# A change to a kernel

A Trainium2 kernel in raw Bass. Each change is traced through the code before it is run; then its result is given, and at the end why.

## The inputs

From the reference program:

~~~python
kernel_name = 'mk_gps_d1_gnn_r32_877eb1'
~~~

The reference program's inputs, by name, type and shape:

~~~text
x: float32 [625, 768]
src: int32 [10625]
dst: int32 [10625]
L0_gnn_W1s: float32 [768, 768]
L0_gnn_b1s: float32 [768]
L0_gnn_W1d: float32 [768, 768]
L0_gnn_b1d: float32 [768]
L0_gnn_attn1: float32 [8, 96]
L0_gnn_ln1_w: float32 [768]
L0_gnn_ln1_b: float32 [768]
L0_gnn_Wos: float32 [768, 768]
L0_gnn_bos: float32 [768]
L0_gnn_Wod: float32 [768, 768]
L0_gnn_bod: float32 [768]
L0_gnn_attno: float32 [1, 768]
L0_gnn_lno_w: float32 [768]
L0_gnn_lno_b: float32 [768]
L0_mix_qkv_w: float32 [2304, 768]
L0_mix_qkv_b: float32 [2304]
L0_mix_proj_w: float32 [768, 768]
L0_mix_proj_b: float32 [768]
L0_mix_proj_mat: float32 [256, 64]
L0_ffn_gate_weight: float32 [8, 768]
L0_ffn_gate_bias: float32 [8]
L0_ffn_w1: float32 [8, 512, 768]
L0_ffn_w2: float32 [8, 768, 512]
L0_ffn_w3: float32 [8, 512, 768]
L0_ffn_sw1: float32 [512, 768]
L0_ffn_sw2: float32 [768, 512]
L0_ffn_sw3: float32 [512, 768]
~~~

## The kernel

This version passes the check below. Parts that the changes do not touch are left out, as marked.

~~~python
from contextlib import ExitStack
import concourse.bass as bass
from concourse import mybir
ACT = mybir.ActivationFunctionType
ALU = mybir.AluOpType
AX = mybir.AxisListType
F32 = mybir.dt.float32
F32R = mybir.dt.float32r
F16 = mybir.dt.float16
I32 = mybir.dt.int32
N = 625
P = 125
T = N // P
D = 768
KC = D // 128
HALF = D // 2
TP = 626
EDGES = 10625
ET = EDGES // P
G = 5
NG = ET // G
HEADS1 = 8
DX = D + HEADS1
# ... lines 24 to 27 left out
INTER = 512
# ... lines 29 to 32 left out
PIECE = 1536
def build(nc, x, src, dst, W1s, b1s, W1d, b1d, attn1, ln1_w, ln1_b, Wos, bos, Wod, bod, attno, lno_w,
          lno_b, qkv_wT, qk_bcols, v_brow, proj_wT, proj_b, proj_matT, gate_wT, gate_bias, moe_w, out):
    ctx = ExitStack()
    with ctx:
        def sem(name):
            return ctx.enter_context(nc.semaphore(name))
        def sb(name, shape, dt, stack=ctx):
            return stack.enter_context(nc.sbuf_tensor(name, shape, dt))
        def zone(tensors):
            with ExitStack() as here:
                return [sb(name, shape, dt, here) for name, shape, dt in tensors]
# ... lines 45 to 49 left out
        HL = [HEADS1, 1]
        dense_logits = [dram(f"dense_logits{l}", (N * N, HL[l])) for l in range(2)]
        ident = sb("ident", [128, 128], F32)
# ... lines 53 to 61 left out
        stats = sb("stats", [P, T, 2, 6], F32)
        mv = sb("mv", [P, T, 2], F32)
        std = sb("std", [P, T], F32)
        rstd = sb("rstd", [P, T], F32)
        eps_ln = sb("eps_ln", [128, 1], F32)
        mxv = sb("mxv", [P, T, HEADS1], F32)
        den = sb("den", [P, T, HEADS1], F32)
        rden = sb("rden", [P, T, HEADS1], F32)
# ... lines 70 to 72 left out
        gate_s = sb("gate_s", [P, T, 8], F32)
# ... lines 74 to 79 left out
        gate_w_hi = sb("gate_w_hi", [128, KC, 8], F32R)
        gate_w_lo = sb("gate_w_lo", [128, KC, 8], F32R)
        ones_row = sb("ones_row", [1, P], F32)
        counts, rows = zone([("counts", [P, T, N], F32), ("rows", [P, 4, D], F32)])
        (hid,) = zone([("hid", [128, 2, IC, TP], F32R)])
        sb("zone_d", [128, T * N + 4 * D], F32)
        fs = sb("fs", [P, T, DX], F32)
# ... lines 87 to 89 left out
        x2 = xt[0:P, :].rearrange("p (t d) -> p t d", t=T)
        (at,) = zone([("at", [128, 2, KC, TP], F32R)])
# ... lines 92 to 94 left out
        dl1 = zone([("dl_a", [P, N * 8], F32), ("dl_b", [P, N * 8], F32), ("de_a", [P, 8, N], F32),
# ... lines 96 to 103 left out
        _, mix_w, mix_out, pmt, v_row, mix_qp = zone([
            ("under_ring", [P, 2 * G * DX], F32), ("mix_w", [128, 2, KC, 3 * 128], F32),
            ("mix_out", [P, T, MH, MD + 1], F32), ("pmt", [128, MF], F32), ("v_row", [1, D], F32),
            ("mix_qp", [128, 2, 2, N], F32)])
        _, wraw9, wp8, wp9 = zone([
            ("under_ring2", [P, 2 * G * DX], F32), ("wraw9", [128, KC, HALF], F32),
            ("wp8", [128, 2, KC, HALF], F32R), ("wp9", [128, 2, KC, HALF], F32R)])
        wp, wraw = [wp0, wp1] * 4 + [wp8, wp9], [wraw0, wraw1] * 4 + [wraw8, wraw9]
# ... lines 112 to 121 stand in the diff
        sb("zone_c", [128, 6 * 6 * INTER + 3 * PIECE + 2 * TP - T * D], F32)
        b1 = sb("b1", [P, T, D], F32)
        ps = ctx.enter_context(nc.psum_tensor("ps", [128, 8, 512], F32))
# ... lines 125 to 128 left out
        ln_var, ln_std, ln_done = sem("ln_var"), sem("ln_std"), sem("ln_done")
        tr_full, tr_hi, tr_lo, xt_copied = sem("tr_full"), sem("tr_hi"), sem("tr_lo"), sem("xt_copied")
        raw_loaded = [sem(f"raw_loaded{i}") for i in range(2)]
        w_hi, w_lo = sem("w_hi"), sem("w_lo")
        mm_full, mm_used = sem("mm_full"), sem("mm_used")
        tables_written = sem("tables_written")
        pool_turn = sem("pool_turn")
        neg_ready, filled = sem("neg_ready"), sem("filled")
        gathered = [[sem(f"gathered{l}_{j}") for j in range(G)] for l in range(2)]
        ext_ready, z_ready, relu_ready = sem("ext_ready"), sem("z_ready"), sem("relu_ready")
# ... lines 139 to 145 stand in the diff
        pt_full = [sem(f"pt_full{l}") for l in range(2)]
# ... lines 147 to 152 stand in the diff
        mixw_loaded = [sem(f"mixw_loaded{i}") for i in range(2)]
# ... lines 154 to 160 stand in the diff
        e_hi, e_lo = sem("e_hi"), sem("e_lo")
        up_full, silu_done, hid_f, hid_hi, hid_lo = (sem(n) for n in
            ("up_full", "silu_done", "hid_f", "hid_hi", "hid_lo"))
        down_full, down_used = sem("down_full"), sem("down_used")
# ... lines 165 to 177 stand in the diff
        def _(sp):
            sp.dma_start(b1[:, :, :], x.rearrange("(t p) d -> p t d", p=P)).then_inc(x_loaded, 16)
            sp.dma_start(src_i[:, :], src.rearrange("(p t) -> p t", p=P)).then_inc(idx_loaded, 16)
            sp.dma_start(dst_i[:, :], dst.rearrange("(p t) -> p t", p=P)).then_inc(idx_loaded, 16)
            def load_rows(slot, v, name):
                sp.dma_start(rows[:, slot, :], row(v)).then_inc(rows_loaded[name], 16)
            def load_half(q):
# ... lines 185 to 187 left out
                sp.dma_start(wraw[q][:, :, :], w.rearrange("(k p) n -> p k n", p=128)
                             [:, :, h * HALF:(h + 1) * HALF]).then_inc(raw_loaded[q % 2], 16)
# ... lines 190 to 195 left out
            sp.dma_start(gate_b[:, :], gate_bias.rearrange("(a d) -> a d", a=1).to_broadcast([P, 8])).then_inc(small_loaded, 16)
            sp.dma_start(gate_w_raw[:, :, :], gate_wT.rearrange("(k p) n -> p k n", p=128)).then_inc(small_loaded, 16)
            def fill(l, cs):
                for c in cs:
                    sp.dma_start(cell_rows[l][c].rearrange("p (h s) -> p h s", s=N),
                                 neg[:, :].unsqueeze(1).to_broadcast([P, HL[l], N])).then_inc(filled, 16)
# ... lines 202 to 207 left out
            def store_tables(l):
                sp.wait_ge(mm_used, 20 * l + 10)
                if l == 0:
                    sp.wait_ge(ext_ready, T)
                sp.dma_start(table_src[l].rearrange("(t p) d -> p t d", p=P), fs[:, :, 0:WL[l]]).then_inc(tables_written, 16)
                sp.wait_ge(mm_used, 20 * l + 20)
                if l == 0:
                    sp.wait_ge(ext_ready, 2 * T)
# ... lines 216 to 229 stand in the diff
            load_logits(0)
            load_rows(2, attno, 'attn2')
            sp.wait_ge(ln_done, 2)
            load_rows(0, bos, 'gat2')
            load_rows(1, bod, 'gat2')
            for q in range(4, 8):
                if q == 4:
                    sp.wait_ge(out_ready[0], T)
# ... lines 238 to 247 left out
            for r in range(KC):
                if r >= 2:
                    sp.wait_ge(mix_full, mix_count("v", r - 2, 0))
                for s in range(3):
                    sp.dma_start(mix_w[:, r % 2, :, s * 128:(s + 1) * 128], qkv_pairs[r][:, :, s, :]).then_inc(mixw_loaded[r % 2], 16)
# ... lines 253 to 267 stand in the diff
                load_piece(0, q)
            with sp.Fori(1, EXPERTS) as e:
                for q in range(6):
                    sp.wait_ge(e_lo, 6 * e + q - 2)
                    load_piece(e, q)
            sp.wait_ge(down_used, EXPERTS * 10)
            sp.dma_start(out.rearrange("(t p) d -> p t d", p=P), x2).then_inc(out_stored, 16)
            sp.wait_ge(out_stored, 16)
        @block.gpsimd
        def _(pool):
            pool.memset(ident[:, :], 0.0).then_inc(const_ready, 1)
# ... lines 279 to 281 left out
            pool.iota(iota_i[:, :], pattern=[[1, TP]], base=0, channel_multiplier=0).then_inc(const_ready, 1)
            pool.memset(eps_ln[:, :], LN_EPS).then_inc(const_ready, 1)
            pool.memset(neg[:, :], NEG).then_inc(neg_ready, 1)
            def edges(l):
# ... lines 286 to 295 left out
                def scatter(j):
                    pool.indirect_dma_start(
                        out=dense_logits[l], out_offset=bass.IndirectOffsetOnAxis(ap=idx_cur[:, j, 2:3], axis=0),
                        in_=logits[:, j, 0:HL[l]], in_offset=None).then_inc(scattered[l], 16)
# ... lines 300 to 322 left out
        def _(act):
            ticks = [0]
            def after(ins):
# ... lines 326 to 334 stand in the diff
                    a = 4 + 2 * (u % 2)
                    act.wait_ge(tr_full, u + 1)
                    act.copy(at[:, 0, k, 0:4 * P], ps[:, a, 0:4 * P])
                    act.copy(at[:, 0, k, 4 * P:N], ps[:, a + 1, 0:P]).then_inc(tr_hi, 1)
            def weights_hi(qs):
                for q in qs:
# ... lines 341 to 343 left out
                    act.copy(wp[q][:, 0, :, :], wraw[q][:, :, :]).then_inc(w_hi, 1)
# ... lines 345 to 349 left out
            def relu(t, j):
                act.wait_ge(z_ready, t + 1)
                act.activation(ring_s[:, j, 0:D], ring_s[:, j, 0:D], ACT.Relu, scale=0.8).then_inc(relu_ready, 1)
# ... lines 353 to 357 left out
            act.wait_ge(hot_used, ET)
            for c in range(T):
                act.copy(counts[:, c, 0:512], ps[0:P, c, :])
# ... lines 361 to 394 stand in the diff
            transposed_hi(1)
            weights_hi([6, 7])
            act.wait_ge(edge_done[1], 1)
            act.wait_ge(tables_written, 64)
            def features(o, src):
                after(act.activation(o, src, ACT.Relu, scale=1.0 / 16))
                return act.activation(o, o, ACT.Copy, bias=1e-3)
            for n, (kind, r, h, i) in enumerate(MIX_STEPS):
                act.wait_ge(mix_full, n + 1)
                b, m = mix_bank(n), r % 2
                if kind in ("q", "k"):
                    which, dstt = (0, mix_qt) if kind == "q" else (1, mix_kt)
                    c0, c1 = MIX_COLS[i]
                    last = act.activation(dstt[:, m, c0:c1], ps[:, b, 0:c1 - c0], ACT.Identity,
                                          bias=qk_bias[:, which * KC + r:which * KC + r + 1])
# ... lines 410 to 416 left out
                elif kind == "qp":
                    c0, c1 = MIX_COLS[i % 2]
                    last = features(mix_qp[:, h, i // 2, c0:c1], ps[:, b, 0:c1 - c0])
                elif kind == "kv":
                    last = act.copy(mix_kv[:, h, :, :], ps[:, b, 0:2 * (MD + 1)].rearrange("p (m d) -> p m d", m=2))
                else:
                    last = act.copy(mix_out[:, :, 2 * r + h, :], ps[0:P, b, 0:T * (MD + 1)].rearrange("p (t d) -> p t d", t=T))
                last.then_inc(mix_used, 1)
# ... lines 425 to 438 stand in the diff
                    act.wait_ge(eraw_loaded[q % 3], 32 * e + 16 * (q // 3 + 1))
                    m, h = q // 2, q % 2
                    act.copy(we[:, 2 * m, h * PIECE:(h + 1) * PIECE], eraw[:, q % 3, :]).then_inc(e_hi, 1)
            def expert(e, first):
# ... lines 443 to 448 left out
                for j in range(IC):
# ... lines 450 to 454 left out
                    act.activation(silu[:, j % 2, 314:TP], ps[:, a + 1, 0:312], ACT.Silu).then_inc(silu_done, 1)
                    act.wait_ge(hid_f, IC * e + j + 1)
                    act.copy(hid[:, 0, j, :], silu[:, j % 2, :]).then_inc(hid_hi, 1)
# ... lines 458 to 461 left out
        def _(dve):
            ticks = [0]
            def after(ins):
# ... lines 465 to 471 stand in the diff
                after(last)
                for t in range(T):
                    last = dve.bn_aggr(mv[:, t, :], stats[:, t, :, :].rearrange("p a b -> p (a b)"))
# ... lines 475 to 493 stand in the diff
                for k in range(KC):
                    u = n * TR + k
                    a = 4 + 2 * (u % 2)
                    dve.wait_ge(tr_hi, u + 1)
                    if n == 0:
                        dve.tensor_copy(xt_v[:, k, 0:4 * P], ps[:, a, 0:4 * P])
                        dve.tensor_copy(xt_v[:, k, 4 * P:N], ps[:, a + 1, 0:P])
                    dve.tensor_tensor(at[:, 1, k, 0:4 * P], ps[:, a, 0:4 * P], at[:, 0, k, 0:4 * P].bitcast(F32), ALU.subtract)
                    dve.tensor_tensor(at[:, 1, k, 4 * P:N], ps[:, a + 1, 0:P], at[:, 0, k, 4 * P:N].bitcast(F32),
                                      ALU.subtract).then_inc(tr_lo, 1)
            def weights_lo(qs):
                for q in qs:
                    dve.wait_ge(w_hi, q + 1)
                    dve.tensor_tensor(wp[q][:, 1, :, :], wraw[q][:, :, :], wp[q][:, 0, :, :].bitcast(F32),
                                      ALU.subtract).then_inc(w_lo, 1)
            def products_out(q, dest, bias_row, name, attention=False, tiles=range(T)):
                h = q % 2
                dve.wait_ge(rows_loaded[name], 48 if name == "gat1" else 32 if name == "gat2" else 16)
                for t in tiles:
                    u = 5 * q + t
                    dve.wait_ge(mm_full, u + 1)
                    dve.tensor_tensor(dest[:, t, h * HALF:(h + 1) * HALF], ps[0:P, u % 4, 0:HALF],
                                      rows[:, bias_row, h * HALF:(h + 1) * HALF], ALU.add).then_inc(mm_used, 1)
                    if attention:
                        dve.wait_ge(mm_used, u + 1)
                        DH = D // HEADS1
                        for a in range(4 * h, 4 * h + 4):
                            part = slice(a * DH, (a + 1) * DH)
# ... lines 522 to 551 left out
            def edges_first():
                DH = D // HEADS1
                dve.wait_ge(prep_done, 1)
                def head(i, j, first):
# ... lines 556 to 565 left out
                    dve.tensor_tensor(ring_s[:, j, :], ring_s[:, j, :], ring_d[:, j, :], ALU.add).then_inc(z_ready, 1)
                def tail(t, j):
                    dve.wait_ge(relu_ready, t + 1)
                    for h in range(HEADS1):
                        part = slice(h * DH, (h + 1) * DH)
# ... lines 571 to 583 left out
            def edges_second():
# ... lines 585 to 587 left out
                def tile(i, j, first, base):
# ... lines 589 to 596 left out
                    dve.tensor_tensor(z, z, ring_d[:, j, 0:D], ALU.add).then_inc(step, 1)
                    dve.wait_ge(step, n + 1)
                    dve.scalar_tensor_tensor(out=z, in0=z, scalar=0.2, in1=z, op0=ALU.mult, op1=ALU.max).then_inc(step, 1)
# ... lines 600 to 608 left out
                def divide():
                    dve.wait_ge(mix_used, len(MIX_STEPS))
                    dve.reciprocal(mix_rden[:, :, :], mix_out[:, :, :, MD]).then_inc(mixr_done, 1)
# ... lines 612 to 617 left out
                for n in range(3 * G):
# ... lines 619 to 625 left out
                    if n > DIV_AT + TR_AT + 1:
                        u = n - DIV_AT - TR_AT - 2
                        products_out(8 + u // T, x2, 3, "proj", tiles=(u % T,))
                for u in range(3 * G - DIV_AT - TR_AT - 2, 2 * T):
# ... lines 630 to 678 stand in the diff
            dense(0, b1)
            dve.wait_ge(rows_loaded["ln1"], 32)
            layer_norm(1, b1, b1, wb=True)
            weights_lo([4, 5])
            transposed_lo(1)
            products_out(4, fs, 0, "gat2")
            weights_lo([6])
            products_out(5, fs, 0, "gat2")
            weights_lo([7])
            products_out(6, fd_stage, 1, "gat2")
# ... lines 689 to 710 stand in the diff
            after(dve.tensor_scalar(gate_s[:, :, :], gate_s[:, :, :], 1.0, None, ALU.add))
            after(dve.reciprocal(gate_s[:, :, :], gate_s[:, :, :]))
            after(dve.tensor_tensor(gate_k[:, :, :], gate_s[:, :, :], gate_b[:, :].unsqueeze(1).to_broadcast([P, T, 8]), ALU.add))
            pairs = gate_k[:, :, :].rearrange("p t (g e) -> p t g e", e=2)
            after(dve.tensor_tensor(gate_g[:, :, :], pairs[:, :, :, 0], pairs[:, :, :, 1], ALU.add))
            def ranks(score, n):
                after(dve.memset(gate_r[:, :, 0:n], 0.0))
# ... lines 718 to 726 left out
            after(dve.tensor_scalar(gate_t[:, :, 0:4], gate_r[:, :, 0:4], 2.0, -BIG, ALU.is_ge, ALU.mult))
            gt2 = gate_t[:, :, 0:4].unsqueeze(3).to_broadcast([P, T, 4, 2])
            after(dve.tensor_tensor(pairs, pairs, gt2, ALU.add))
            ranks(gate_k, 8)
            after(dve.tensor_scalar(gate_t[:, :, :], gate_r[:, :, :], 2.0, None, ALU.is_lt))
            after(dve.tensor_tensor(gate_s[:, :, :], gate_s[:, :, :], gate_t[:, :, :], ALU.mult))
            after(dve.tensor_reduce(gate_g[:, :, 0:1].rearrange("p t a -> p (t a)"), gate_s[:, :, :], AX.X, ALU.add))
# ... lines 734 to 746 stand in the diff
                    w = cw[:, t, slice(e, e + 1) if isinstance(e, int) else bass.ds(e, 1)]
                    dve.wait_ge(down_full, 10 * e + u + 1)
                    if u > 0:
                        dve.wait_ge(down_used, 10 * e + u)
                    dve.scalar_tensor_tensor(out=x2[:, t, h * HALF:(h + 1) * HALF], in0=ps[0:P, u % 8, 0:HALF], scalar=w,
                                             in1=x2[:, t, h * HALF:(h + 1) * HALF], op0=ALU.mult, op1=ALU.add).then_inc(down_used, 1)
            def hidden(e, first):
                for j in range(IC):
                    a = 4 * (j % 2) + 2
                    dve.wait_ge(silu_done, IC * e + j + 1)
                    dve.tensor_tensor(silu[:, j % 2, 0:314], silu[:, j % 2, 0:314], ps[:, a, 0:314], ALU.mult)
                    dve.tensor_tensor(silu[:, j % 2, 314:TP], silu[:, j % 2, 314:TP], ps[:, a + 1, 0:312], ALU.mult).then_inc(hid_f, 1)
# ... lines 759 to 765 stand in the diff
                down_out(e - 1)
                split_lo(e, (4, 5))
# ... lines 768 to 770 left out
        def _(pe):
            def mm3(o, lt, r, start, stop):
                pe.matmul(o, lt(0), r(0), start=start, stop=False)
                pe.matmul(o, lt(0), r(1), start=False, stop=False)
                return pe.matmul(o, lt(1), r(0), start=False, stop=stop)
            def transposes(n, srct):
                for k in range(KC):
                    u = n * TR + k
                    a = 4 + 2 * (u % 2)
                    if u >= 2:
                        pe.wait_ge(tr_lo, u - 1)
                    for t in range(T):
                        o = ps[:, a, t * P:(t + 1) * P] if t < 4 else ps[:, a + 1, 0:P]
                        last = pe.transpose(o, srct[:, t, k * 128:(k + 1) * 128], ident[0:P, 0:P])
                    last.then_inc(tr_full, 1)
            def products(q):
                pe.wait_ge(w_lo, q + 1)
                for t in range(T):
                    u = 5 * q + t
                    if u >= 4:
                        pe.wait_ge(mm_used, u - 3)
# ... lines 792 to 797 left out
            pe.wait_ge(ln_done, 1)
            transposes(0, b1)
            pe.wait_ge(tr_lo, TR)
            for q in range(4):
                products(q)
            pe.wait_ge(mm_used, 20)
# ... lines 804 to 815 left out
                count(j, False)
            with pe.Fori(1, NG) as i:
# ... lines 818 to 850 stand in the diff
            pe.wait_ge(ln_done, 2)
            transposes(1, b1)
            pe.wait_ge(tr_lo, 2 * TR)
            for q in range(4, 8):
                products(q)
            pe.wait_ge(mm_used, 40)
# ... lines 857 to 860 left out
            for n, (kind, r, h, i) in enumerate(MIX_STEPS):
# ... lines 862 to 897 left out
                else:
                    emptied("qp", r, h)
                    emptied("kv", r, h)
                    for t in range(T):
                        for f in range(2):
                            last = pe.matmul(ps[0:P, b, t * (MD + 1):(t + 1) * (MD + 1)], mix_qp[:, h, f, t * P:(t + 1) * P],
# ... lines 904 to 906 left out
            transposes(2, b1)
            pe.wait_ge(tr_lo, 3 * TR)
            for q in (8, 9):
# ... lines 910 to 925 stand in the diff
                pe.wait_ge(e_lo, 6 * e + 4)
                for j in range(IC):
                    if j >= 2:
# ... lines 929 to 934 stand in the diff
                            for k in range(KC):
                                last = mm3(o, lambda s: w13[m][s][:, k, j * 128:(j + 1) * 128],
                                           lambda s: at[:, s, k, a:b_], k == 0, k == KC - 1)
                    last.then_inc(up_full, 1)
                pe.wait_ge(e_lo, 6 * e + 6)
# ... lines 940 to 965 left out
MIX_STEPS = mixer_steps()
# ... lines 967 to 969 left out
def mix_bank(n):
    kind, _, h, _ = MIX_STEPS[n]
# ... lines 972 to 1018 left out
~~~

## The check

Each version is built for the chip and then run in the instruction-level simulator with its race detector on. The run must end, and the outputs must be finite and agree with the reference within bounds. A version can fail by a data race, a semaphore race, a deadlock, NaN or inf, wrong values, a read of memory that it has not written, or a refusal by the build. The simulator fills memory that was never written with NaN and refuses most reads of bytes that still belong to an earlier tile.

## Change 1, to the kernel above

~~~diff
--- before.py
+++ after.py
@@ -112,10 +112,11 @@
         _, neg, elu_o_t, elu_m_t = zone([
             ("under_neg", [P, 6 * KC * HALF + T * DX], F32), ("neg", [P, N], F32),
             ("elu_o", [P, D], F32), ("elu_m", [P, D], F32)])
-        dl2a, dl2b, de2a, de2b, dpt2, gnn, elu_m2 = zone([
-            ("dl2_a", [P, N], F32), ("dl2_b", [P, N], F32), ("de2_a", [P, 1, N], F32), ("de2_b", [P, 1, N], F32),
-            ("dpt2", [P, 5 * P], F32), ("gnn", [P, T, D], F32), ("elu_m2", [P, D], F32)])
-        _, elu_o2 = zone([("under_elu2", [P, 2 * G * DX + 5 * KC * HALF], F32), ("elu_o2", [P, D], F32)])
+        dl2, dpt2, elu_o2, elu_m2 = zone([
+            ("dl2", [P, T, N], F32), ("dpt2", [P, 4 * N], F32), ("elu_o2", [P, D], F32), ("elu_m2", [P, D], F32)])
+        _, gnn, _, xf = zone([
+            ("under_gnn", [P, 2 * G * DX], F32), ("gnn", [P, T, D], F32),
+            ("under_xf", [P, 6 * 6 * INTER - 2 * G * DX - 2 * T * D], F32), ("xf", [P, T, D], F32)])
         (we,) = zone([("we", [128, 6, 6 * INTER], F32R)])
         _, eraw, silu = zone([("under_we", [128, 6 * 6 * INTER], F32), ("eraw", [128, 3, PIECE], F32),
                               ("silu", [128, 2, TP], F32)])
@@ -139,7 +140,7 @@
         edge_done = [sem(f"edge_done{l}") for l in range(2)]
         scattered = [sem(f"scattered{l}") for l in range(2)]
         hot_ready, hot_used, counts_ready = sem("hot_ready"), sem("hot_used"), sem("counts_ready")
-        dl_loaded = [[sem(f"dl_loaded{l}_{i}") for i in range(2)] for l in range(2)]
+        dl_loaded = [[sem(f"dl_loaded{l}_{i}") for i in range((2, T)[l])] for l in range(2)]
         max_ready = [sem(f"max_ready{l}") for l in range(2)]
         exp_ready = [sem(f"exp_ready{l}") for l in range(2)]
         probs_ready = [sem(f"probs_ready{l}") for l in range(2)]
@@ -147,6 +148,7 @@
         pt_copied = [sem(f"pt_copied{l}") for l in range(2)]
         agg_full = [sem(f"agg_full{l}") for l in range(2)]
         elu_min = [sem(f"elu_min{l}") for l in range(2)]
+        elu_max = [sem(f"elu_max{l}") for l in range(2)]
         elu_exp = [sem(f"elu_exp{l}") for l in range(2)]
         out_ready = [sem(f"out_ready{l}") for l in range(2)]
         mixc_loaded = sem("mixc_loaded")
@@ -154,7 +156,8 @@
         mix_full, mix_used = sem("mix_full"), sem("mix_used")
         mixr_done = sem("mixr_done")
         mixo_done = sem("mixo_done")
-        xagain_loaded = sem("xagain_loaded")
+        xagain_loaded, xagain_used = sem("xagain_loaded"), sem("xagain_used")
+        xf_ready, xf_full, xf_hi, xf_lo = sem("xf_ready"), sem("xf_full"), sem("xf_hi"), sem("xf_lo")
         gate_full, gate_exp, gate_done = sem("gate_full"), sem("gate_exp"), sem("gate_done")
         gw_hi, gw_lo = sem("gw_hi"), sem("gw_lo")
         eraw_loaded = [sem(f"eraw_loaded{i}") for i in range(3)]
@@ -165,13 +168,19 @@
         out_stored = sem("out_stored")
         step = sem("step")
         astep = sem("astep")
+        def pt_psum(u):
+            return ps[0:P, 2 * (u % 2):2 * (u % 2) + 2, :].rearrange("p a b -> p (a b)")[:, 512 - 4 * P:512 + P]
+        def xf_psum(c):
+            return (ps[:, 2 * (c % 2):2 * (c % 2) + 2, :].rearrange("p a b -> p (a b)")[:, 512 - 4 * P:512 + 2 * P]
+                    .rearrange("p (k n) -> p k n", k=KC))
         block = ctx.enter_context(nc.Block())
         TR = KC
         MM = 10
         cell_rows = [dense_logits[l].rearrange("(t p s) h -> t p (s h)", t=T, p=P) for l in range(2)]
         weights = [W1s, W1d, Wos, Wod, proj_wT]
         half_of = [(w, h) for w in weights for h in range(2)]
-        gd_groups = [(HL[l] * T + 3) // 4 for l in range(2)]
+        PT_SLOTS = 4
+        AGG_LAG, COPY_LAG, NORM_LAG, ELU_LAG, OUT_LAG = 2, (3, 1), (4, 2), (5, 2), (6, 2)
         def row(v):
             return v.rearrange("(a d) -> a d", a=1).to_broadcast([P, D])
         @block.sync
@@ -216,14 +225,16 @@
                 sp.dma_start(table_dst[l].rearrange("(t p) d -> p t d", p=P), fd_stage[:, :, 0:WL[l]]).then_inc(tables_written, 16)
             def load_logits(l):
                 sp.wait_ge(scattered[l], 16 * ET)
-                bufs = [dl1[0], dl1[1]] if l == 0 else [dl2a, dl2b]
                 sp.wait_ge(edge_done[l], ET)
                 if l == 0:
                     sp.wait_ge(hot_used, ET)
                 for c in range(T):
+                    if l == 1:
+                        sp.dma_start(dl2[:, c, :], cell_rows[l][c]).then_inc(dl_loaded[l][c], 16)
+                        continue
                     if c >= 2:
                         sp.wait_ge(exp_ready[l], (c - 1) * HL[l])
-                    sp.dma_start(bufs[c % 2][:, :], cell_rows[l][c]).then_inc(dl_loaded[l][c % 2], 16)
+                    sp.dma_start(dl1[c % 2][:, :], cell_rows[l][c]).then_inc(dl_loaded[l][c % 2], 16)
             store_tables(0)
             load_rows(0, ln1_w, 'ln1')
             load_rows(1, ln1_b, 'ln1')
@@ -253,15 +264,13 @@
             sp.wait_ge(mix_full, mix_count("v", KC - 1, 0))
             load_half(8)
             load_half(9)
+            sp.wait_ge(tr_full, 3 * TR)
+            sp.dma_start(b1[:, :, :], x.rearrange("(t p) d -> p t d", p=P)).then_inc(xagain_loaded, 16)
             load_logits(1)
-            sp.wait_ge(out_ready[1], T)
-            sp.wait_ge(mm_used, 50)
-            sp.dma_start(fs[:, :, 0:D], x.rearrange("(t p) d -> p t d", p=P)).then_inc(xagain_loaded, 16)
             def load_piece(e, q):
                 sp.dma_start(eraw[:, q % 3, :], moe_w[bass.ds(e, 1) if not isinstance(e, int) else slice(e, e + 1), q, :, :]
                              .rearrange("a p n -> (a p) n")).then_inc(eraw_loaded[q % 3], 16)
-            sp.wait_ge(tr_lo, 4 * TR)
-            sp.wait_ge(gate_full, 1)
+            sp.wait_ge(xagain_used, 1)
             for q in range(6):
                 if q >= 3:
                     sp.wait_ge(e_lo, q - 2)
@@ -326,9 +335,9 @@
                 ticks[0] += 1
                 ins.then_inc(astep, 1)
                 act.wait_ge(astep, ticks[0])
-            def ln_sqrt(n):
+            def ln_sqrt(n, ts=slice(0, T)):
                 act.wait_ge(ln_var, n + 1)
-                act.activation(std[:, :], mv[:, :, 1], ACT.Sqrt, bias=eps_ln[0:P, :]).then_inc(ln_std, 1)
+                act.activation(std[:, ts], mv[:, ts, 1], ACT.Sqrt, bias=eps_ln[0:P, :]).then_inc(ln_std, 1)
             def transposed_hi(n, keep=False):
                 for k in range(KC):
                     u = n * TR + k
@@ -361,34 +370,41 @@
                 b, o = (5, c * 113) if c < 4 else (6, 0)
                 last = act.copy(counts[:, c, 512:N], ps[0:P, b, o:o + 113])
             last.then_inc(counts_ready, 1)
+            def xf_transposed_hi(c):
+                act.wait_ge(xf_full, c + 1)
+                act.copy(at[:, 0, :, c * P:(c + 1) * P], xf_psum(c)).then_inc(xf_hi, 1)
             def dense(l):
                 H = HL[l]
-                bufs = [dl1[0], dl1[1]] if l == 0 else [dl2a, dl2b]
-                ebufs = [dl1[2], dl1[3]] if l == 0 else [de2a, de2b]
                 pt = dl1[4] if l == 0 else dpt2
-                def exps(c):
-                    act.wait_ge(max_ready[l], c + 1)
-                    if c >= 2:
-                        act.wait_ge(pt_full[l], gd_groups[l] * (c - 1))
-                    lv = bufs[c % 2][:, :].rearrange("p (s h) -> p h s", h=H)
-                    for h in range(H):
-                        act.activation(ebufs[c % 2][:, h, :], lv[:, h, :], ACT.Exp,
-                                       bias=mxv[:, c, h:h + 1]).then_inc(exp_ready[l], 1)
-                def copies(c):
-                    for g in range(gd_groups[l]):
-                        act.wait_ge(pt_full[l], gd_groups[l] * c + g + 1)
-                        if g == 0 and c >= 1:
-                            act.wait_ge(agg_full[l], c)
-                        n = min(4, T * H - 4 * g)
-                        act.copy(pt[:, 4 * g * P:(4 * g + n) * P], ps[0:P, g % 4, 0:n * P]).then_inc(pt_copied[l], 1)
-                exps(0)
-                for c in range(T):
-                    copies(c)
-                    if c + 1 < T:
-                        exps(c + 1)
-                    act.wait_ge(elu_min[l], c + 1)
-                    elu_m = (elu_m_t, elu_m2)[l][:, :]
-                    act.activation(elu_m, elu_m, ACT.Exp).then_inc(elu_exp[l], 1)
+                for u in range(H * T + OUT_LAG[l]):
+                    if u < H * T:
+                        c, h = divmod(u, H)
+                        if h == 0:
+                            act.wait_ge(max_ready[l], c + 1)
+                        if l == 0:
+                            if c >= 2:
+                                act.wait_ge(pt_full[l], u - 2 * H + 1)
+                            o, i = dl1[2 + c % 2][:, h, :], dl1[c % 2][:, :].rearrange("p (s h) -> p h s", h=H)[:, h, :]
+                        else:
+                            o = i = dl2[:, c, :]
+                        act.activation(o, i, ACT.Exp, bias=mxv[:, c, h:h + 1]).then_inc(exp_ready[l], 1)
+                    v = u - COPY_LAG[l]
+                    if 0 <= v < H * T:
+                        act.wait_ge(pt_full[l], v + 1)
+                        if v >= PT_SLOTS:
+                            act.wait_ge(agg_full[l], v - PT_SLOTS + 1)
+                        m = v % PT_SLOTS
+                        act.copy(pt[:, m * N:(m + 1) * N], pt_psum(v)).then_inc(pt_copied[l], 1)
+                    c, rest = divmod(u - ELU_LAG[l] + 1, H)
+                    if rest == 0 and 1 <= c <= T:
+                        elu_m = (elu_m_t, elu_m2)[l][:, :]
+                        act.wait_ge(elu_min[l], c)
+                        act.activation(elu_m, elu_m, ACT.Exp).then_inc(elu_exp[l], 1)
+                        if l == 1:
+                            ln_sqrt(2 + 2 * (c - 1), slice(c - 1, c))
+                            if c >= 3:
+                                xf_transposed_hi(c - 3)
+                            ln_sqrt(3 + 2 * (c - 1), slice(c - 1, c))
             dense(0)
             ln_sqrt(1)
             weights_hi([4, 5])
@@ -425,14 +441,13 @@
             act.wait_ge(mixo_done, 1)
             weights_hi([8, 9])
             transposed_hi(2)
-            dense(1)
-            ln_sqrt(2)
             act.wait_ge(small_loaded, 48)
             act.copy(gate_w_hi[:, :, :], gate_w_raw[:, :, :]).then_inc(gw_hi, 1)
-            ln_sqrt(3)
-            transposed_hi(3)
+            dense(1)
+            xf_transposed_hi(3)
+            xf_transposed_hi(4)
             act.wait_ge(gate_full, 1)
-            act.activation(gate_s[:, :, :], ps[0:P, 0, 0:T * 8].rearrange("p (t e) -> p t e", t=T), ACT.Exp,
+            act.activation(gate_s[:, :, :], ps[0:P, 7, 0:T * 8].rearrange("p (t e) -> p t e", t=T), ACT.Exp,
                            scale=-1.0).then_inc(gate_exp, 1)
             def split_hi(e, qs):
                 for q in qs:
@@ -465,7 +480,7 @@
                 ticks[0] += 1
                 ins.then_inc(step, 1)
                 dve.wait_ge(step, ticks[0])
-            def layer_norm(n, srct, dstt, wb=None):
+            def layer_norm(n, srct, dstt, wb=False):
                 for t in range(T):
                     for h in range(2):
                         last = dve.bn_stats(stats[:, t, h, :], srct[:, t, h * HALF:(h + 1) * HALF])
@@ -475,19 +490,18 @@
                 last.then_inc(ln_var, 1)
                 dve.wait_ge(ln_std, n + 1)
                 after(dve.reciprocal(rstd[:, :], std[:, :]))
-                for t in range(T):
-                    last = dve.tensor_scalar(dstt[:, t, :], srct[:, t, :], mv[:, t, 0:1], rstd[:, t:t + 1],
-                                             ALU.subtract, ALU.mult)
-                if wb is None:
-                    last.then_inc(ln_done, 1)
-                    dve.wait_ge(ln_done, n + 1)
-                    return
-                after(last)
-                for op, s in ((ALU.mult, 0), (ALU.add, 1)):
+                if wb:
+                    for s, op0, op1 in ((0, ALU.subtract, ALU.mult), (1, ALU.mult, ALU.add)):
+                        for t in range(T):
+                            last = dve.scalar_tensor_tensor(
+                                out=dstt[:, t, :], in0=(srct, dstt)[s][:, t, :],
+                                scalar=(mv[:, t, 0:1], rstd[:, t:t + 1])[s], in1=rows[:, s, :], op0=op0, op1=op1)
+                        if s == 0:
+                            after(last)
+                else:
                     for t in range(T):
-                        last = dve.tensor_tensor(dstt[:, t, :], dstt[:, t, :], rows[:, s, :], op)
-                    if s == 0:
-                        after(last)
+                        last = dve.tensor_scalar(dstt[:, t, :], srct[:, t, :], mv[:, t, 0:1], rstd[:, t:t + 1],
+                                                 ALU.subtract, ALU.mult)
                 last.then_inc(ln_done, 1)
                 dve.wait_ge(ln_done, n + 1)
             def transposed_lo(n):
@@ -630,49 +644,106 @@
                     products_out(8 + u // T, x2, 3, "proj", tiles=(u % T,))
                 ticks[0] = base + 2 * ET
             edges_first()
+            def chunk_norm(n, c, src):
+                for h in range(2):
+                    last = dve.bn_stats(stats[:, c, h, :], src[:, h * HALF:(h + 1) * HALF])
+                after(last)
+                dve.bn_aggr(mv[:, c, :], stats[:, c, :, :].rearrange("p a b -> p (a b)")).then_inc(ln_var, 1)
+                dve.wait_ge(ln_std, n + 1)
+                after(dve.reciprocal(rstd[:, c:c + 1], std[:, c:c + 1]))
+            def xf_transposed_lo(c):
+                dve.wait_ge(xf_hi, c + 1)
+                cols = slice(c * P, (c + 1) * P)
+                dve.tensor_tensor(at[:, 1, :, cols], xf_psum(c), at[:, 0, :, cols].bitcast(F32), ALU.subtract).then_inc(xf_lo, 1)
             def dense(l, dest):
                 H = HL[l]
                 DH = D // H
-                bufs = [dl1[0], dl1[1]] if l == 0 else [dl2a, dl2b]
-                ebufs = [dl1[2], dl1[3]] if l == 0 else [de2a, de2b]
                 elu_o, elu_m = (elu_o_t[:, :], elu_m_t[:, :]) if l == 0 else (elu_o2[:, :], elu_m2[:, :])
-                def maxima(c):
-                    dve.wait_ge(dl_loaded[l][c % 2], 16 * (c // 2 + 1))
-                    lv = bufs[c % 2][:, :].rearrange("p (s h) -> p h s", h=H)
-                    after(dve.tensor_reduce(mxv[:, c, 0:H], lv, AX.X, ALU.max))
+                def maxima(c, h0, h1):
+                    if h0 == 0:
+                        dve.wait_ge(dl_loaded[l][(c % 2, c)[l]], 16 * (c // 2 + 1) if l == 0 else 16)
+                    lv = dl1[c % 2][:, :].rearrange("p (s h) -> p h s", h=H) if l == 0 else dl2[:, c:c + 1, :]
+                    return dve.tensor_reduce(mxv[:, c, h0:h1], lv[:, h0:h1, :], AX.X, ALU.max)
+                def negate(c):
                     dve.tensor_scalar(mxv[:, c, 0:H], mxv[:, c, 0:H], -1.0, None, ALU.mult).then_inc(max_ready[l], 1)
-                maxima(0)
-                for c in range(T):
-                    for h in range(H):
-                        dve.wait_ge(exp_ready[l], H * c + h + 1)
-                        last = dve.tensor_tensor_reduce(ebufs[c % 2][:, h, :], ebufs[c % 2][:, h, :], counts[:, c, :],
-                                                        1.0, 0.0, ALU.mult, ALU.add, den[:, c, h:h + 1])
-                    last.then_inc(probs_ready[l], 1)
-                    if c + 1 < T:
-                        maxima(c + 1)
-                    dve.wait_ge(probs_ready[l], c + 1)
-                    after(dve.tensor_scalar(rden[:, c, 0:H], den[:, c, 0:H], 1e-30, None, ALU.max))
-                    after(dve.reciprocal(rden[:, c, 0:H], rden[:, c, 0:H]))
-                    dve.wait_ge(agg_full[l], c + 1)
-                    pv = ps[0:P, 4 + 2 * (c % 2):6 + 2 * (c % 2), 0:HALF]
-                    if H == 1:
-                        last = dve.tensor_scalar(elu_o.rearrange("p (a d) -> p a d", a=2), pv, rden[:, c, 0:1], None, ALU.mult)
-                    else:
-                        for b in range(2):
-                            last = dve.tensor_tensor(
-                                elu_o[:, b * HALF:(b + 1) * HALF].rearrange("p (h d) -> p h d", d=DH),
-                                pv[:, b, :].rearrange("p (h d) -> p h d", d=DH),
-                                rden[:, c, 4 * b:4 * b + 4].unsqueeze(2).to_broadcast([P, 4, DH]), ALU.mult)
-                    after(last)
-                    dve.tensor_scalar(elu_m, elu_o, 0.0, None, ALU.min).then_inc(elu_min[l], 1)
-                    dve.wait_ge(elu_exp[l], c + 1)
-                    after(dve.scalar_tensor_tensor(out=elu_o, in0=elu_o, scalar=0.0, in1=elu_m, op0=ALU.max, op1=ALU.add))
-                    if l == 0:
-                        dve.scalar_tensor_tensor(out=dest[:, c, :], in0=elu_o, scalar=-1.0, in1=b1[:, c, :],
-                                                 op0=ALU.add, op1=ALU.add).then_inc(out_ready[l], 1)
-                    else:
-                        dve.tensor_scalar(dest[:, c, :], elu_o, -1.0, None, ALU.add).then_inc(out_ready[l], 1)
+                after(maxima(0, 0, H))
+                negate(0)
+                if l == 1:
+                    for c in range(1, T):
+                        after(maxima(c, 0, 1))
+                        negate(c)
+                for u in range(H * T + OUT_LAG[l]):
+                    if u < H * T:
+                        c, h = divmod(u, H)
+                        dve.wait_ge(exp_ready[l], u + 1)
+                        e = dl1[2 + c % 2][:, h, :] if l == 0 else dl2[:, c, :]
+                        dve.tensor_tensor_reduce(e, e, counts[:, c, :], 1.0, 0.0, ALU.mult, ALU.add,
+                                                 den[:, c, h:h + 1]).then_inc(probs_ready[l], 1)
+                        if l == 0 and c + 1 < T and 1 <= h <= 4:
+                            last = maxima(c + 1, 2 * (h - 1), 2 * h)
+                            if h == 4:
+                                after(last)
+                                negate(c + 1)
+                    if l == 1 and u == 1:
+                        dve.memset(at[:, :, :, N:TP].bitcast(F32), 0.0)
+                        dve.wait_ge(xagain_loaded, 16)
+                        dve.wait_ge(mm_used, 50)
+                        for t in range(T):
+                            last = dve.tensor_tensor(x2[:, t, :], x2[:, t, :], b1[:, t, :], ALU.add)
+                        last.then_inc(xagain_used, 1)
+                        dve.wait_ge(xagain_used, 1)
+                    c, rest = divmod(u - NORM_LAG[l] + 1, H)
+                    if rest == 0 and 1 <= c <= T:
+                        c -= 1
+                        dve.wait_ge(probs_ready[l], H * (c + 1))
+                        after(dve.tensor_scalar(rden[:, c, 0:H], den[:, c, 0:H], 1e-30, None, ALU.max))
+                        after(dve.reciprocal(rden[:, c, 0:H], rden[:, c, 0:H]))
+                        dve.wait_ge(agg_full[l], H * (c + 1))
+                        pv = ps[0:P, 4 + 2 * (c % 2):6 + 2 * (c % 2), 0:HALF]
+                        if H == 1:
+                            last = dve.tensor_scalar(elu_o.rearrange("p (a d) -> p a d", a=2), pv, rden[:, c, 0:1], None, ALU.mult)
+                        else:
+                            for b in range(2):
+                                last = dve.tensor_tensor(
+                                    elu_o[:, b * HALF:(b + 1) * HALF].rearrange("p (h d) -> p h d", d=DH),
+                                    pv[:, b, :].rearrange("p (h d) -> p h d", d=DH),
+                                    rden[:, c, 4 * b:4 * b + 4].unsqueeze(2).to_broadcast([P, 4, DH]), ALU.mult)
+                        after(last)
+                        dve.tensor_scalar(elu_m, elu_o, 0.0, None, ALU.min).then_inc(elu_min[l], 1)
+                        if l == 0:
+                            last = dve.scalar_tensor_tensor(out=elu_o, in0=elu_o, scalar=0.0, in1=b1[:, c, :],
+                                                            op0=ALU.max, op1=ALU.add)
+                        else:
+                            last = dve.tensor_scalar(elu_o, elu_o, 0.0, -1.0, ALU.max, ALU.add)
+                        last.then_inc(elu_max[l], 1)
+                    c, rest = divmod(u - OUT_LAG[l] + 1, H)
+                    if rest == 0 and 1 <= c <= T:
+                        c -= 1
+                        dve.wait_ge(elu_exp[l], c + 1)
+                        dve.wait_ge(elu_max[l], c + 1)
+                        if l == 0:
+                            last = dve.scalar_tensor_tensor(out=dest[:, c, :], in0=elu_m, scalar=-1.0, in1=elu_o,
+                                                            op0=ALU.add, op1=ALU.add)
+                        else:
+                            last = dve.tensor_tensor(dest[:, c, :], elu_m, elu_o, ALU.add)
+                        last.then_inc(out_ready[l], 1)
+                        if l == 1:
+                            finish(c)
                 dve.wait_ge(out_ready[l], T)
+            def finish(c):
+                dve.wait_ge(out_ready[1], c + 1)
+                o = gnn[:, c, :]
+                chunk_norm(2 + 2 * c, c, o)
+                after(dve.scalar_tensor_tensor(out=o, in0=o, scalar=mv[:, c, 0:1], in1=rows[:, 0, :],
+                                               op0=ALU.subtract, op1=ALU.mult))
+                after(dve.scalar_tensor_tensor(out=o, in0=o, scalar=rstd[:, c:c + 1], in1=rows[:, 1, :],
+                                               op0=ALU.mult, op1=ALU.add))
+                after(dve.tensor_tensor(x2[:, c, :], x2[:, c, :], o, ALU.add))
+                if c >= 2:
+                    xf_transposed_lo(c - 2)
+                chunk_norm(3 + 2 * c, c, x2[:, c, :])
+                dve.tensor_scalar(xf[:, c, :], x2[:, c, :], mv[:, c, 0:1], rstd[:, c:c + 1],
+                                  ALU.subtract, ALU.mult).then_inc(xf_ready, 1)
             dve.wait_ge(counts_ready, 1)
             dve.wait_ge(scattered[0], 16 * ET)
             first_indices()
@@ -689,22 +760,20 @@
             products_out(7, fd_stage, 1, "gat2")
             dve.memset(mix_v[:, :, :, :, MD:MD + 1], 1.0).then_inc(prep_done, 1)
             edges_second()
-            dense(1, gnn)
             dve.wait_ge(rows_loaded["ln2"], 32)
-            layer_norm(2, gnn, gnn, wb=True)
-            dve.wait_ge(mm_used, 50)
-            dve.wait_ge(xagain_loaded, 16)
-            for t in range(T):
-                last = dve.tensor_tensor(x2[:, t, :], x2[:, t, :], gnn[:, t, :], ALU.add)
-            after(last)
-            for t in range(T):
-                last = dve.tensor_tensor(x2[:, t, :], x2[:, t, :], fs[:, t, 0:D], ALU.add)
-            after(last)
             dve.wait_ge(gw_hi, 1)
             dve.tensor_tensor(gate_w_lo[:, :, :], gate_w_raw[:, :, :], gate_w_hi[:, :, :].bitcast(F32), ALU.subtract).then_inc(gw_lo, 1)
-            layer_norm(3, x2, b1)
-            dve.memset(at[:, :, :, N:TP].bitcast(F32), 0.0)
-            transposed_lo(3)
+            dense(1, gnn)
+            xf_transposed_lo(3)
+            xf_transposed_lo(4)
+            def split_lo(e, qs):
+                for q in qs:
+                    dve.wait_ge(e_hi, 6 * e + q + 1)
+                    m, h = q // 2, q % 2
+                    part = slice(h * PIECE, (h + 1) * PIECE)
+                    dve.tensor_tensor(we[:, 2 * m + 1, part], eraw[:, q % 3, :], we[:, 2 * m, part].bitcast(F32),
+                                      ALU.subtract).then_inc(e_lo, 1)
+            split_lo(0, range(4))
             def cmp(o, a, b, op):
                 after(dve.tensor_tensor(o, a, b, op))
             dve.wait_ge(gate_exp, 1)
@@ -734,13 +803,6 @@
             after(dve.tensor_scalar(gate_g[:, :, 0:1], gate_g[:, :, 0:1], 1e-6, None, ALU.add))
             after(dve.reciprocal(gate_g[:, :, 0:1], gate_g[:, :, 0:1]))
             after(dve.tensor_tensor(cw[:, :, 0:8], gate_s[:, :, :], gate_g[:, :, 0:1].to_broadcast([P, T, 8]), ALU.mult))
-            def split_lo(e, qs):
-                for q in qs:
-                    dve.wait_ge(e_hi, 6 * e + q + 1)
-                    m, h = q // 2, q % 2
-                    part = slice(h * PIECE, (h + 1) * PIECE)
-                    dve.tensor_tensor(we[:, 2 * m + 1, part], eraw[:, q % 3, :], we[:, 2 * m, part].bitcast(F32),
-                                      ALU.subtract).then_inc(e_lo, 1)
             def down_out(e):
                 for u in range(10):
                     t, h = u // 2, u % 2
@@ -759,7 +821,7 @@
                     dve.wait_ge(hid_hi, IC * e + j + 1)
                     dve.tensor_tensor(hid[:, 1, j, :], silu[:, j % 2, :], hid[:, 0, j, :].bitcast(F32),
                                       ALU.subtract).then_inc(hid_lo, 1)
-            split_lo(0, range(6))
+            split_lo(0, (4, 5))
             hidden(0, True)
             with dve.Fori(1, EXPERTS) as e:
                 split_lo(e, range(4))
@@ -818,33 +880,46 @@
                 for j in range(G):
                     pe.wait_ge(hot_ready, G * i + j + 1)
                     count(j, False)
+            def xf_transposes(c):
+                pe.wait_ge(xf_ready, c + 1)
+                if c >= 2:
+                    pe.wait_ge(xf_lo, c - 1)
+                else:
+                    pe.wait_ge(pt_copied[1], T)
+                for k in range(KC):
+                    last = pe.transpose(xf_psum(c)[:, k, :], xf[:, c, k * 128:(k + 1) * 128], ident[0:P, 0:P])
+                last.then_inc(xf_full, 1)
             def dense(l):
                 H = HL[l]
                 DH = D // H
-                ebufs = [dl1[2], dl1[3]] if l == 0 else [de2a, de2b]
                 pt = dl1[4] if l == 0 else dpt2
-                for c in range(T):
-                    pe.wait_ge(probs_ready[l], c + 1)
-                    for g in range(gd_groups[l]):
-                        if g >= 4:
-                            pe.wait_ge(pt_copied[l], gd_groups[l] * c + g - 3)
-                        for n in range(4 * g, min(4 * g + 4, H * T)):
-                            h, s = n // T, n % T
-                            last = pe.transpose(ps[0:P, g % 4, (n % 4) * P:(n % 4 + 1) * P],
-                                                ebufs[c % 2][:, h, s * P:(s + 1) * P], ident[0:P, 0:P])
+                for u in range(H * T + AGG_LAG):
+                    if u < H * T:
+                        c, h = divmod(u, H)
+                        pe.wait_ge(probs_ready[l], u + 1)
+                        if u >= 2:
+                            pe.wait_ge(pt_copied[l], u - 1)
+                        e = dl1[2 + c % 2][:, h, :] if l == 0 else dl2[:, c, :]
+                        for s in range(T):
+                            last = pe.transpose(pt_psum(u)[:, s * P:(s + 1) * P], e[:, s * P:(s + 1) * P], ident[0:P, 0:P])
                         last.then_inc(pt_full[l], 1)
-                    pe.wait_ge(pt_copied[l], gd_groups[l] * (c + 1))
-                    if c >= 2:
-                        pe.wait_ge(elu_min[l], c - 1)
-                    for h in range(H):
+                    v = u - AGG_LAG
+                    if v >= 0:
+                        c, h = divmod(v, H)
+                        m = v % PT_SLOTS
+                        pe.wait_ge(pt_copied[l], v + 1)
+                        if h == 0 and c >= 2:
+                            pe.wait_ge(elu_min[l], c - 1)
                         for part in range(1 if H > 1 else 2):
                             w = DH if H > 1 else HALF
                             col = h * DH + part * HALF
                             o = ps[0:P, 4 + 2 * (c % 2) + col // HALF, col % HALF:col % HALF + w]
                             for s in range(T):
-                                last = pe.matmul(o, pt[:, (h * T + s) * P:(h * T + s + 1) * P], fs[:, s, col:col + w],
+                                last = pe.matmul(o, pt[:, m * N + s * P:m * N + (s + 1) * P], fs[:, s, col:col + w],
                                                  start=s == 0, stop=s == T - 1)
-                    last.then_inc(agg_full[l], 1)
+                        last.then_inc(agg_full[l], 1)
+                        if l == 1 and c >= 2:
+                            xf_transposes(c - 2)
             pe.wait_ge(counts_ready, 1)
             dense(0)
             pe.wait_ge(out_ready[0], T)
@@ -910,16 +985,20 @@
                 products(q)
             pe.wait_ge(mm_used, 50)
             dense(1)
-            pe.wait_ge(ln_done, 4)
-            transposes(3, b1)
-            pe.wait_ge(tr_lo, 4 * TR)
+            def gate_product(t):
+                pe.wait_ge(xf_lo, t + 1)
+                for k in range(KC):
+                    last = mm3(ps[0:P, 7, t * 8:(t + 1) * 8], lambda s: at[:, s, k, t * P:(t + 1) * P],
+                               lambda s: (gate_w_hi, gate_w_lo)[s][:, k, :], k == 0, k == KC - 1)
+                return last
+            xf_transposes(3)
             pe.wait_ge(gw_lo, 1)
-            for t in range(T):
-                for k in range(KC):
-                    last = mm3(ps[0:P, 0, t * 8:(t + 1) * 8], lambda s: at[:, s, k, t * P:(t + 1) * P],
-                               lambda s: (gate_w_hi, gate_w_lo)[s][:, k, :], k == 0, k == KC - 1)
-            last.then_inc(gate_full, 1)
-            pe.wait_ge(gate_exp, 1)
+            pe.wait_ge(elu_min[1], 4)
+            for t in range(3):
+                gate_product(t)
+            xf_transposes(4)
+            gate_product(3)
+            gate_product(4).then_inc(gate_full, 1)
             w13 = [[we[:, 2 * m + s, :].rearrange("p (k i) -> p k i", i=INTER) for s in range(2)] for m in range(2)]
             w2v = [we[:, 4 + s, :].rearrange("p (k d) -> p k d", d=D) for s in range(2)]
             def expert(e, first):
@@ -929,6 +1008,8 @@
                         pe.wait_ge(hid_f, IC * e + j - 1)
                     elif not first:
                         pe.wait_ge(down_used, 10 * e - (0 if j == 0 else 2))
+                    elif j == 1:
+                        pe.wait_ge(gate_exp, 1)
                     for m in range(2):
                         for n, (a, b_) in enumerate(((0, 314), (314, TP))):
                             o = ps[:, 4 * (j % 2) + 2 * m + n, 0:b_ - a]
~~~

### Trace

1. The hunks, in order:
- Zones: `dl2_a/b`, `de2_a/b` go; `dl2` [P,T,N], `dpt2` [P,4*N], `elu_o2`, `elu_m2` share a zone at the ring base; `gnn` and `xf` are placed behind pads.
- Semaphores: `dl_loaded[1]` grows to 5; `elu_max`, `xagain_used`, `xf_ready`, `xf_full`, `xf_hi`, `xf_lo` are new.
- `pt_psum` and `xf_psum` use banks 0-1 or 2-3; `PT_SLOTS` and the lag tables are new.
- SP: second-layer logits load into five `dl2` slots; x is reloaded into `b1`; expert pieces wait on `xagain_used`.
- ACT: `ln_sqrt` by chunk, `xf_transposed_hi`, `dense` by head, gate read from bank 7.
- DVE: fused `layer_norm`, `chunk_norm`, `xf_transposed_lo`, `dense` by head, `finish`, earlier `split_lo`.
- PE: `xf_transposes`, `dense` by head, `gate_product`, a `gate_exp` wait in `expert`.

2. Zone sizes. `dl2`+`dpt2`+`elu_o2`+`elu_m2` is 3125+2500+768+768 = 7161 floats, against the ring pad 2*5*776 = 7760. `gnn` therefore starts past the zone's end. The `xf` pad is 18432-7760-7680 = 2992, so `xf` starts at 7760+3840+2992 = 14592 and ends at 18432, the base of `eraw`. `eraw` pieces do not overwrite it. The rest of the layout is left out.

3. PSUM shapes. `pt_psum(u)` takes flat columns 12 to 637: four blocks of 125 end at 512, and the fifth starts bank a+1. `xf_psum` takes 12 to 762, that is, four blocks and then two. No transpose output straddles a bank; the Trainium skill's PSUM page limits one matmul output to one bank, and this holds.

4. `layer_norm(wb=True)`: pass 0 computes (x-mean)*row0, pass 1 multiplies by rstd and adds row1. `after(last)` separates the passes, and the last op increments `ln_done`. The scalars are [P,1] and both tensors sit in SBUF. The values match the old sequence.

5. Layer 0, H=8, loop u = 0 to 45. PE transposes u after `probs_ready >= u+1` and `pt_copied >= u-1`, so the bank pair of u-2 has been emptied. ACT copies v = u-3 into slot v%4 after `agg_full >= v-3`, so aggregation v-4 has read that slot. The exp for c>=2 waits `pt_full >= u-15`, which covers transpose u-16 of the same `dl1[2+c%2]` head.

6. Could layer 0 block? At u=8 ACT needs `max_ready >= 2`, produced by DVE at u=4, h=4. At u=11 DVE needs `agg_full >= 8`; PE gives it at u=9 after `pt_copied >= 8`, and ACT copies v=7 at u=10. ACT's ELU for c=1 comes at u=12, DVE's output at u=13. For the last chunk, DVE norm falls at u=43, ACT ELU at u=44, output at u=45, inside the range of 46. Nothing in layer 0 waits on a later increment.

7. Layer 0 ELU values: `elu_o` becomes max(o,0)+b1 while ACT forms exp(min(o,0)); the output is `elu_m - 1 + elu_o`. `elu_exp` and `elu_max` guard the last op. The result equals the old one.

8. Aggregation banks: chunk c uses 4+2*(c%2) and the next. Chunk c+2 waits `elu_min >= c+1` in terms of its own index c-1, after the DVE read of `pv` has completed through `after(last)`. Reader and writer are kept apart.

9. Layer 1, H=1, DVE prelude: five maxima and five negations, giving `max_ready` 5. `dl2` slot c is loaded under its own semaphore. Exp and the product run in place on `dl2[:, c, :]`, ordered by `exp_ready` and `probs_ready`.

10. Layer 1 on ACT, with `COPY_LAG[1] = 1` and `ELU_LAG[1] = 2`. Copies are v = u-1; ELU index is c = u-1:
- u=1: exp 1, copy 0.
- u=2: exp 2, copy 1, ELU 1, `ln_sqrt(2)`, `ln_sqrt(3)`.
- u=3: exp 3, copy 2, ELU 2, `ln_sqrt(4)`, `ln_sqrt(5)`.
- u=4: exp 4, copy 3, ELU 3, `ln_sqrt(6)`, then `if c >= 3: xf_transposed_hi(c - 3)`, that is `xf_transposed_hi(0)`.
- u=5: copy 4, ELU 4, and so on.

11. Layer 1 on PE. At u=4 it transposes 4 into banks 0-1 (waits `probs_ready >= 5`, `pt_copied >= 3`), then aggregates v=2 (`pt_copied >= 3`, `elu_min >= 1`), then calls `xf_transposes(0)`. That one waits `xf_ready >= 1`, given by `finish(0)`, and, as c<2, `pe.wait_ge(pt_copied[1], T)` with T = 625//125 = 5.

12. Is the fifth `pt_copied[1]` available then? Only `act.copy(pt[...]...).then_inc(pt_copied[l], 1)` increments it. Through ACT's u=4 the copies are v = 0,1,2,3: the value is 4. Copy 4 is ACT's u=5.

13. Does ACT get to u=5? At u=4 `exp_ready` 5 and copy 3 pass: `pt_full >= 4` holds and v=3 needs no `agg_full`. ELU 3 needs `elu_min >= 3`, which DVE gives at u=4 after aggregation 2, issued by PE before its blocked wait. `ln_sqrt(6)` needs `ln_var` 7, from `finish(2)`'s first `chunk_norm`; that also passes. Then `act.wait_ge(xf_full, 1)` stands. `xf_full` is incremented only at the end of `xf_transposes(0)`.

14. So ACT waits for `xf_full` 1, PE waits for `pt_copied[1]` 5, and the copy giving 5 is behind ACT's wait on its own in-order stream. DVE joins: `finish(2)` calls `xf_transposed_lo(0)`, waiting on `xf_hi` 1. No other engine increments any of these. A suspicion that the order inside ACT's u=4 might put copy 4 first closes against the code: `v = u - COPY_LAG[l]` is 3 there.

15. Remaining places. x reload into `b1` follows `tr_full >= 3*TR`, after PE read `b1`; DVE adds it after `xagain_loaded`. Gate bank 7 waits `elu_min[1] >= 4`, after chunk 3's read. `expert` for j=1 waits `gate_exp` before reusing banks 4-7. These close, but execution never gets to the gate.

16. Forecast: everything up to the second `dense` is expected to run; there the cycle ACT u=4 → PE `xf_transposes(0)` → ACT u=5 holds on every schedule. No earlier race or bad value was found in the printed lines, so a deadlock is the first failure.

Verdict before the run: it deadlocks (chance of passing: 3 in 100).

### Result

The version deadlocked.

~~~text
DeadlockException: Deadlock detected!
simulate(): machine quiescent with 27 timeline(s) still parked — deadlock:
  core 0 I-1498: parked on SemWait { wait: SyncWait { sync_type: semaphore, id: 185, ant_name: Some("xf_full"), wait_mode: sem_ge_imm, wait_value: Some(1), wait_reg: None }, receive_overhead_ns: 8 }
  core 0 I-162: parked on SemWait { wait: SyncWait { sync_type: semaphore, id: 197, ant_name: Some("e_lo"), wait_mode: sem_ge_imm, wait_value: Some(1), wait_reg: None }, receive_overhead_ns: 0 }
  core 0 I-2886: parked on SemWait { wait: SyncWait { sync_type: semaphore, id: 186, ant_name: Some("xf_hi"), wait_mode: sem_ge_imm, wait_value: Some(1), wait_reg: None }, receive_overhead_ns: 7 }
[cut]
~~~

## Trying a fix

Step 14 found this cycle: I-1498 parks on `xf_full` 1, I-2886 on `xf_hi` 1; `e_lo` 1 is downstream. Banks 0-1 still hold transpose 4, so the `pt_copied[1]` wait must stay. Copy 4 must precede `xf_transposed_hi(0)`; `COPY_LAG[1] = 0` does that.

~~~diff
--- before.py
+++ after.py
@@ -181,5 +181,5 @@
         half_of = [(w, h) for w in weights for h in range(2)]
         PT_SLOTS = 4
-        AGG_LAG, COPY_LAG, NORM_LAG, ELU_LAG, OUT_LAG = 2, (3, 1), (4, 2), (5, 2), (6, 2)
+        AGG_LAG, COPY_LAG, NORM_LAG, ELU_LAG, OUT_LAG = 2, (3, 0), (4, 2), (5, 2), (6, 2)
         def row(v):
             return v.rearrange("(a d) -> a d", a=1).to_broadcast([P, D])
~~~

At ACT's u=4, copy 4 needs `pt_full` 5 and `agg_full` 1. PE gives both before `xf_transposes(0)`, since DVE's product 4 precedes `finish(2)`. Each earlier copy u likewise needs only product u, so no new cycle appears. Layer 0 keeps its lag, and sizes stay unchanged. Later chunks and the gate close on the printed waits; the remaining risk is a race or value fault that the deadlock hid, particularly where left-out lines reuse memory. Chance of passing: 85 in 100.

The patched version passed the check.

The run confirms that with the layer-1 lag at 0 the whole program passes the check (it was not run on a chip). The patch cures the cycle and gives up ACT's one-trip lag between exp and copy there. Calling `xf_transposed_hi` and `xf_transposed_lo` a chunk later is an untested alternative. "Needs only product u" is false: from u=2, PE's transpose u also waits for `pt_copied` u-1. Earlier copies give that count, so it closes no cycle.

## Why change 1 failed

The rule comes from the code: each engine reaches its waits in program order, so an increment placed behind a wait cannot help to satisfy it. Before the change, PE issued `transposes(3, b1)` only after the whole of `dense(1)` and `ln_done` 4, and ACT called `transposed_hi(3)` only after its own `dense(1)`, so no copy stood behind such a wait. A chip would hang too (not run): the Trainium skill's page on debugging hangs lists unsatisfiable semaphore waits as a cause.

The trace in hindsight. The forecast was right, and by the real cause; steps 10 to 14 decided it and hold. The failing run already showed that layer 0 does not block, since its printed waits belong to the second layer and the expert loads. Step 2 rested partly on a left-out layout, as it says. The gate and `expert` reading in step 15 was not reached by the failing run; the patched version ran through those lines and passed, which fits that reading.

To carry over. When software-pipelined stages with per-engine lags gain a wait on another engine, run the trip where it first applies on each engine, and check that the engine that makes the awaited increments makes the last of them before any wait of its own that depends on the waiting engine getting past the new wait.
